# Low-rank multi-head attention with a shared expert and top-1 routed experts

A Trainium2 kernel in raw Bass, and a series of changes to it. Each change is traced through the code, then its result is given.

The kernel normalizes the input in eight chunks of 512 tokens, projects it to Q, K and V through block-diagonal low-rank factors, and adds attention, a shared expert and top-1 routed experts into `RES`. Q and K are split into three bf16 parts, written to DRAM and reloaded as stacked operands, so that bf16 matmuls approach fp32 scores, and row maxima are found ahead of the softmax. Tokens are scattered by expert into 40 slot tiles, which run through bank 7 of `PS`, the first four before the attention loop and the others in its gaps. The five engines each run one instruction stream, and hand-written counting semaphores order them and their DMAs. SBUF areas `U1` and `U2` and the PSUM banks are reused by several phases, each reuse guarded by such counts.

## The inputs

The reference program's inputs, by name, type and shape:

~~~text
L0_attn_x: float32 [4, 1024, 128]
L0_attn_Uq: float32 [8, 16, 32]
L0_attn_Vq: float32 [8, 32, 16]
L0_attn_bq: float32 [8, 16]
L0_attn_Uk: float32 [8, 16, 32]
L0_attn_Vk: float32 [8, 32, 16]
L0_attn_bk: float32 [8, 16]
L0_attn_Uv: float32 [8, 16, 32]
L0_attn_Vv: float32 [8, 32, 16]
L0_attn_bv: float32 [8, 16]
L0_ffn_ln_w: float32 [128]
L0_ffn_ln_b: float32 [128]
L0_ffn_router_w: float32 [128, 8]
L0_ffn_gate_w: float32 [8, 128, 256]
L0_ffn_up_w: float32 [8, 128, 256]
L0_ffn_down_w: float32 [8, 256, 128]
L0_ffn_sh_gate: float32 [128, 256]
L0_ffn_sh_up: float32 [128, 256]
L0_ffn_sh_down: float32 [256, 128]
~~~

## The kernel

This version passes the check below. Parts that the changes do not touch are left out, as marked.

~~~python
import concourse.bass as bass
from concourse import mybir
from contextlib import ExitStack
def build_kernel(nc, x, UqT, Vq, bq, UkT, Vk, bk, UvT, Vv, bv, ln_w, ln_b, router_w,
                 gate_w, up_w, down_w, sh_gate, sh_up, sh_down, out):
    F32, BF16 = mybir.dt.float32, mybir.dt.bfloat16
    I32, U32 = mybir.dt.int32, mybir.dt.uint32
    ALU, ACT, AX = mybir.AluOpType, mybir.ActivationFunctionType, mybir.AxisListType
    ds = bass.ds
    nc.disable_value_cache = True
    P = 128
    B, S, D = x.shape
    H, R, DH = Vq.shape
    E, _, I = gate_w.shape
    NT, TB = B * S // P, S // P
    CH = 512
    TC = CH // P
    NCH = B * S // CH
    HG = 4
    G = H // HG
    IC = I // P
    NS = -(-(B * S + E * (P - 1)) // P)
    EPS, SCALE = 1e-5, float(DH) ** -0.5
    Q_PART = (0, 0, 0, 1, 1, 2)
    K_PART = (0, 1, 2, 0, 1, 0)
    NPART, NSLOT = 3, len(Q_PART)
    KR = NSLOT * DH
    KM = KR + NPART
    VM = 32
    UPB = G * 2 * TB
    QUADS = HG * TB * 2 // 4
    LEAD = 5
    ROW = D + 2
    TILE_AT = (1, 9, 17, 25, 37, 45, 57, 69, 77, 85, 101, 109)
    STAGES = {"yx": 0, "gu": 2, "ht": 6}
    HID_AFTER = 2
    OUT_AT = (35, 67, 99, 1000)
    NM_AT = {4 * (QUADS - LEAD + 2) + 1: 1, 4 * (2 * QUADS - LEAD + 2) + 1: 2}
    PRE_AT, PRE_GAPS = (1, 6, 11, 16), 22
    PRE_STAGES = {"yx": 0, "gu": 1, "ht": 4}
    NPRE, NTB = len(PRE_AT), len(TILE_AT)
    NBT = -(-(NS - NPRE) // NTB)
    NS = NPRE + NBT * NTB
    assert NBT == B - 1 and NPRE % 2 == 0 and NTB % 2 == 0
    def uses(tile_at, stages, nm_at, out_at):
        found = [(n + d, kind, k) for k, n in enumerate(tile_at) for kind, d in stages.items()]
        found += [(n, "nm", a) for n, a in nm_at.items()] + [(n, "out", j) for j, n in enumerate(out_at)]
        found.sort()
        assert len({n for n, _, _ in found}) == len(found)
        return {n: (kind, k) for n, kind, k in found}, {(kind, k): i for i, (_, kind, k) in enumerate(found)}
    PRE_USE, PRE_IX = uses(PRE_AT, PRE_STAGES, {0: 0}, ())
    BAT_USE, BAT_IX = uses(TILE_AT, STAGES, NM_AT, OUT_AT)
    END_USE, END_IX = uses(TILE_AT[:1], {"yx": 0}, {n: a for n, a in NM_AT.items() if a == 1}, OUT_AT)
    split_scr = nc.dram_tensor("split_scr", [2, NPART, D, B * S], BF16, kind="Internal").ap()
    slot_x = nc.dram_tensor("slot_x", [(NS + 2) * P, ROW], F32, kind="Internal").ap()
    slot_y = nc.dram_tensor("slot_y", [NS * P, D], F32, kind="Internal").ap()
# ... lines 57 to 59 left out
    with ctx:
        def sb(name, shape, dt=F32):
            return ctx.enter_context(nc.sbuf_tensor(name, shape, dt))
        def sem(name):
            return ctx.enter_context(nc.semaphore(name))
        QS = sb("QS", [P, 2, H, S], BF16)
        KS = sb("KS", [P, 2, H, S], BF16)
        VALL = sb("VALL", [P, NT, H, DH + 1])
        RES = sb("RES", [P, NT, D])
        ZALL = sb("ZALL", [P, NT, ROW])
        XFT = sb("XFT", [P, B * S])
        U1 = sb("U1", [P, 7168])
        XN = U1[:, 0:1024].rearrange("p (s t d) -> p s t d", s=2, t=TC)
        XNT = U1[:, 1024:2048].rearrange("p (s n) -> p s n", s=2)
        QF = U1[:, 2048:4096].rearrange("p (s k n) -> p s k n", s=2, k=2)
        PARTS = U1[:, 4096:7168].bitcast(BF16).rearrange("p (s k a n) -> p s k a n", s=2, k=2, a=NPART)
        TH = U1[:, 0:1024].rearrange("p (c n) -> p c n", c=IC)
        HID = U1[:, 1024:3072].rearrange("p (s c n) -> p s c n", s=2, c=IC)
        PREF = U1[:, 2048:2304].rearrange("p (t e) -> p t e", t=NT)
        T128 = U1[:, 2304:2560].rearrange("p (e t) -> p e t", e=E)
        TIDX = U1[:, 2560:2560 + NS * E].rearrange("p (t e) -> p t e", t=NS)
        TOT = U1[:, 3072:3328].rearrange("p (e t) -> p e t", e=E)
        INC = U1[:, 3328:3584].rearrange("p (e t) -> p e t", e=E)
        PR = U1[:, 0:4096].rearrange("p (s j n) -> p s j n", s=4, j=2)
        VST = U1[:, 4096:6144].rearrange("p (g t j m) -> p g t j m", g=G, t=TB, j=HG)
        OSB = U1[:, 6144:6656]
        U2 = sb("U2", [P, 2308 + 256])
        FACBD = U2[:, 0:6 * G * HG * DH].rearrange(
            "p (k f g j d) -> p k f g j d", k=3, f=2, g=G, j=HG)
        THR = U2[:, 0:512].rearrange("p (s n) -> p s n", s=2)
        HR = U2[:, 512:1024].rearrange("p (s n) -> p s n", s=2)
        HRT = U2[:, 1024:1536].rearrange("p (s n) -> p s n", s=2)
        XS = U2[:, 2304:2304 + 2 * ROW].rearrange("p (s n) -> p s n", s=2)
        XET = U2[:, 1792:2048].rearrange("p (s n) -> p s n", s=2)
        OTM = U2[:, 1536:1792].rearrange("p (t h d) -> p t h d", t=TC, h=HG)
        YS = U2[:, 2048:2304].rearrange("p (s n) -> p s n", s=2)
        WGU = sb("WGU", [P, E, 2 * I])
        WD = sb("WD", [P, E, IC, D])
        SHGU = sb("SHGU", [P, 2 * I])
        SHD = sb("SHD", [P, IC, D])
        RW = sb("RW", [P, E])
        FAC = sb("FAC", [P, 3, 2, G, DH])
        BLK = sb("BLK", [P, HG * DH])
        WQKV = sb("WQKV", [P, 3, D])
        BQK = sb("BQK", [P, 2])
        LNC = sb("LNC", [P, 2])
        BVR = sb("BVR", [P, D])
        IDF = sb("IDF", [P, P])
        IDB = sb("IDB", [P, P], BF16)
        TRI = sb("TRI", [P, P])
        ONE = sb("ONE", [P, P])
        ONEB = sb("ONEB", [NPART, P], BF16)
        ST = sb("ST", [P, 4, TC, 6])
        MV = sb("MV", [P, 4, TC, 2])
        RSTD = sb("RSTD", [P, 4, TC])
        NHALF = sb("NHALF", [P, TC])
        LG = sb("LG", [P, NT, E])
        MXL = sb("MXL", [P, NT])
        OH = sb("OH", [P, NT, E])
        SCO = sb("SCO", [P, 2, NT])
        ZER = sb("ZER", [P, E * NT])
        CNT = sb("CNT", [P, E])
        NTE = sb("NTE", [P, E])
        ENDT = sb("ENDT", [P, E])
        BASE = sb("BASE", [P, E])
        TEF = sb("TEF", [P, NS])
        TEI = sb("TEI", [P, NS], I32)
        DST = sb("DST", [P, NT])
        DSTI = sb("DSTI", [P, NT], U32)
        MXP = sb("MXP", [P, 2, HG * TB, 2])
        NMF = sb("NMF", [P, 2, HG * TB])
        NMP = sb("NMP", [P, 2, TB, NPART, HG], BF16)
        NMT = U1[0:NPART * HG, 6656:7168].bitcast(BF16)
        REC = sb("REC", [P, TC, HG])
        PS = ctx.enter_context(nc.psum_tensor("PS", [P, 8, CH], F32))
        x_in = [sem(f"x_in{s}") for s in range(2)]
        w_in, w2_in, w3_in, consts = sem("w_in"), sem("w2_in"), sem("w3_in"), sem("consts")
        fac_bd, wqkv_ps, wqkv_ready = sem("fac_bd"), sem("wqkv_ps"), sem("wqkv_ready")
        var_done, rstd_done = sem("var_done"), sem("rstd_done")
        pool_past = sem("pool_past")
        dve_steps, pool_steps = sem("dve_steps"), sem("pool_steps")
        xn_done, z_done, res_done = (sem(n) for n in ("xn_done", "z_done", "res_done"))
        xnT_ps, xnT_ev, qkv_ps, qk_ev, v_ev = (sem(n) for n in ("xnT_ps", "xnT_ev", "qkv_ps", "qk_ev", "v_ev"))
        zT_ps, xfT_ev, lg_ps = (sem(n) for n in ("zT_ps", "xfT_ev", "lg_ps"))
        rest_done, part1_done, parts_done = sem("rest_done"), sem("part1_done"), sem("parts_done")
        parts_out = [sem(f"parts_out{s}") for s in range(2)]
        stack_in = sem("stack_in")
        sh_gu, sh_th, sh_h, sh_y, sh_add = (sem(n) for n in ("sh_gu", "sh_th", "sh_h", "sh_y", "sh_add"))
        mxl_done, tanh_done, score_done, oh_done, rank_ps, place_done = (sem(n) for n in (
            "mxl_done", "tanh_done", "score_done", "oh_done", "rank_ps", "place_done"))
        tile_expert = sem("tile_expert")
        zero_out, scat_out = sem("zero_out"), sem("scat_out")
        xs_in = [sem(f"xs_in{s}") for s in range(2)]
        ys_out = [sem(f"ys_out{s}") for s in range(2)]
        tile_th, tile_h = sem("tile_th"), sem("tile_h")
        yg_in, routed_add = sem("yg_in"), sem("routed_add")
        a_ps, a_max, nm_done, nm_in = (sem(n) for n in ("a_ps", "a_max", "nm_done", "nm_in"))
        misc_ps, misc_read = sem("misc_ps"), sem("misc_read")
        s_ps, p_done, pv_done, o_ev, o_done = (sem(n) for n in ("s_ps", "p_done", "pv_done", "o_ev", "o_done"))
        ones_in, vst_done, out_stored = sem("ones_in"), sem("vst_done"), sem("out_stored")
        block = ctx.enter_context(nc.Block())
        N_W = 12
        N_W2, N_W3 = 3, 2 + IC
        N_STACK = 2 * NSLOT
        def misc(b, ix):
            return ix if b is None else b * len(BAT_IX) + (len(PRE_IX) + ix)
        def tile(b, k):
            return k if b is None else b * NTB + (NPRE + k)
        class Steps:
            def __init__(self, eng, s):
                self.eng, self.sem, self.n = eng, s, 0
            def done(self, ins):
                self.n += 1
                ins.then_inc(self.sem, 1)
                self.eng.wait_ge(self.sem, self.n)
        @block.sync
        def _(sp):
            def load_x(b, s):
                t = ds(b * (2 * TC) + s * TC, TC)
                sp.dma_start(RES[:, t, :], x_t[:, t, :]).then_inc(x_in[s], 16)
            load_x(0, 0)
            load_x(0, 1)
            for k, (u, v) in enumerate(((UqT, Vq), (UkT, Vk), (UvT, Vv))):
                sp.dma_start(FAC[:, k, 0, :, :], v.rearrange("(g h) r d -> (h r) g d", g=G)).then_inc(w_in, 16)
                sp.dma_start(FAC[:, k, 1, :, :], u.rearrange("(g h) r d -> (h r) g d", g=G)).then_inc(w_in, 16)
            for k, t in enumerate((bq, bk)):
                sp.dma_start(BQK[:, k:k + 1], t.rearrange("h (d o) -> (h d) o", o=1)).then_inc(w_in, 16)
            sp.dma_start(BVR[:, :], bv.rearrange("h d -> (h d)").partition_broadcast(P)).then_inc(w_in, 16)
            for k, t in enumerate((ln_w, ln_b)):
                sp.dma_start(LNC[:, k:k + 1], t.rearrange("(d o) -> d o", o=1)).then_inc(w_in, 16)
            sp.dma_start(RW[:, :], router_w).then_inc(w_in, 16)
            for b in range(1, B):
                for s in range(2):
# ... lines 193 to 195 left out
            sp.dma_start(slot_x.rearrange("(p a) d -> p a d", p=P),
                         ZER[:, 0:ROW].unsqueeze(1).to_broadcast([P, NS + 2, ROW])).then_inc(zero_out, 16)
            sp.dma_start(KS[KR:KM, :, :, :].rearrange("p a h t -> p (a h t)").rearrange("p (n m) -> p n m", m=P),
                         ONEB[:, :].unsqueeze(1).to_broadcast([NPART, 2 * H * S // P, P])).then_inc(ones_in, 16)
            def load_stack(b, par):
                for slot in range(NSLOT):
                    rows = slice(slot * DH, (slot + 1) * DH)
                    for k, (T, part) in enumerate(((QS, Q_PART), (KS, K_PART))):
                        src = split_scr[k, part[slot], :, ds(b * S, S)].rearrange("(h d) t -> d h t", h=H)
                        sp.dma_start(T[rows, par, :, :], src).then_inc(stack_in, 16)
# ... lines 206 to 225 left out
            def load_rows(b, k):
                sp.dma_start(XS[:, k % 2, :], slot_x[ds(tile(b, k) * P, P), :]).then_inc(xs_in[k % 2], 16)
            def follow(b, use, ix):
                for kind, k in use.values():
# ... lines 230 to 232 left out
                    if kind == "yx" and (b is not None or k):
                        sp.wait_ge(misc_read, misc(b, ix[kind, k] + 1))
                        sp.dma_start(slot_y[ds(tile(b, k - 1) * P, P), :], YS[:, (k - 1) % 2, :]).then_inc(ys_out[(k - 1) % 2], 16)
                    if kind == "nm":
                        sp.wait_ge(misc_read, misc(b, ix[kind, k] + 1))
# ... lines 238 to 254 left out
            for qh in range(2):
                sp.wait_ge(o_done, (B - 1) * 4 + 3 + qh)
                t = slice((B - 1) * TB + qh * TC, (B - 1) * TB + (qh + 1) * TC)
                sp.dma_start(out_t[:, t, :], RES[:, t, :]).then_inc(out_stored, 16)
            sp.wait_ge(out_stored, 16 * (B + 1))
        @block.gpsimd
        def _(pool):
            o = Steps(pool, pool_steps)
            nc.gpsimd.memset(ZER[:, :], 0.0)
            nc.gpsimd.memset(ONEB[:, :], 1.0).then_inc(consts, 1)
            nc.gpsimd.memset(IDF[:, :], 0.0)
            nc.gpsimd.memset(NHALF[:, :], -0.5)
            nc.gpsimd.memset(IDB[:, :], 0.0)
            o.done(nc.gpsimd.memset(ONE[:, :], 1.0))
            for m in (IDF, IDB):
                nc.gpsimd.affine_select(out=m[:, :], in_=m[:, :], compare_op=ALU.not_equal, fill=1.0,
                                        base=0, pattern=[[-1, P]], channel_multiplier=1)
            nc.gpsimd.affine_select(out=TRI[:, :], in_=ONE[:, :], compare_op=ALU.is_gt, fill=0.0,
                                    base=0, pattern=[[1, P]], channel_multiplier=-1).then_inc(consts, 1)
            mask = BLK[:, :].rearrange("p (j d) -> p j d", j=HG)
            o.done(nc.gpsimd.affine_select(out=mask, in_=ONE[:, 0:HG * DH].rearrange("p (j d) -> p j d", j=HG),
                                           compare_op=ALU.is_ge, fill=0.0, base=0,
                                           pattern=[[-R, HG], [0, DH]], channel_multiplier=1))
            o.done(nc.gpsimd.affine_select(out=mask, in_=mask, compare_op=ALU.is_ge, fill=0.0, base=R - 1,
                                           pattern=[[R, HG], [0, DH]], channel_multiplier=-1))
            NF = 6 * G
            pool.wait_ge(w_in, 16 * N_W)
            nc.gpsimd.tensor_tensor(FACBD[:, :, :, :, :, :].rearrange("p k f g j d -> p (k f g) j d"),
                                    FAC[:, :].rearrange("p k f g d -> p (k f g) d").unsqueeze(2).to_broadcast([P, NF, HG, DH]),
                                    mask.unsqueeze(1).to_broadcast([P, NF, HG, DH]), ALU.mult).then_inc(fac_bd, 1)
            nc.gpsimd.memset(VALL[:, :, :, DH:DH + 1], 1.0)
            def root(v, slot):
                pool.wait_ge(var_done, v + 1)
                nc.gpsimd.tensor_tensor(RSTD[:, slot, :], RSTD[:, slot, :], NHALF[:, :], ALU.pow).then_inc(rstd_done, 1)
            root(0, 0)
            for n in range(NCH + 1):
                if n + 1 < NCH:
                    root(2 * n + 1, (n + 1) % 2)
                if n < NCH:
                    root(2 * n + (2 if n + 1 < NCH else 1), 2 + n % 2)
                    t = slice(n * TC, (n + 1) * TC)
                    pool.wait_ge(xn_done, n + 1)
                    nc.gpsimd.tensor_tensor(RES[:, t, :], RES[:, t, :], XN[:, n % 2], ALU.add).then_inc(res_done, 1)
                if n:
                    s = (n - 1) % 2
                    pool.wait_ge(part1_done, n)
                    nc.gpsimd.tensor_tensor(PARTS[:, s, :, 2, :], QF[:, s], PARTS[:, s, :, 1, :],
                                            ALU.subtract).then_inc(parts_done, 1)
            pool.wait_ge(parts_done, NCH)
            nc.gpsimd.iota(PREF[:, :, :], pattern=[[0, NT], [-1, E]], base=E, channel_multiplier=0,
                           allow_small_or_imprecise_dtypes=True)
            nc.gpsimd.iota(T128[:, :, :], pattern=[[0, E], [P, NT]], base=0, channel_multiplier=0,
                           allow_small_or_imprecise_dtypes=True)
            nc.gpsimd.iota(TIDX[:, :, :], pattern=[[1, NS], [0, E]], base=0, channel_multiplier=0,
                           allow_small_or_imprecise_dtypes=True).then_inc(consts, 1)
            pool.wait_ge(place_done, 1)
            pool.wait_ge(zero_out, 16)
            for t in range(NT):
                pool.indirect_dma_start(out=slot_x[:, :], out_offset=bass.IndirectOffsetOnAxis(ap=DSTI[:, t:t + 1], axis=0),
                                        in_=ZALL[:, t, :], in_offset=None).then_inc(scat_out, 16)
            for s in range(2):
                pool.wait_ge(parts_out[s], 16 * 2 * B)
            pool.wait_ge(v_ev, NCH)
            o.done(nc.gpsimd.memset(U1[:, 4096:6144], 0.0))
            def stage_v(b, g):
                nc.gpsimd.tensor_copy(VST[:, g, :, :, 0:DH + 1],
                                      VALL[:, ds(b * TB, TB), g * HG:(g + 1) * HG, :]).then_inc(vst_done, 1)
            stage_v(0, 0)
            stage_v(0, 1)
            with pool.Fori(0, B - 1) as b:
                for g in range(G):
                    pool.wait_ge(pv_done, b * UPB + ((g + 1) * (UPB // G)))
                    pool.sem_inc(pool_past, 1)
                    stage_v(b + 1, g)
            for s in range(2):
                pool.wait_ge(ys_out[s], 16 * (NS // 2))
            pool.wait_ge(scat_out, 16 * NT)
            def gather(t0, t1):
                for t in range(t0, t1):
                    pool.indirect_dma_start(out=ZALL[:, t, 0:D], out_offset=None, in_=slot_y[:, :],
                                            in_offset=bass.IndirectOffsetOnAxis(ap=DSTI[:, t:t + 1], axis=0)).then_inc(yg_in, 16)
            def add(t0, t1):
                nc.gpsimd.tensor_tensor(RES[:, t0:t1, :], RES[:, t0:t1, :], ZALL[:, t0:t1, 0:D], ALU.add).then_inc(routed_add, 1)
            gather(NT - TB, NT)
            pool.wait_ge(yg_in, 16 * TB)
            pool.wait_ge(sh_add, NCH)
            add(NT - TB, NT)
            gather(0, NT - TB)
            pool.wait_ge(yg_in, 16 * NT)
            pool.wait_ge(o_done, 4 * (B - 1))
            add(0, NT - TB)
        @block.scalar
        def _(act):
            act.wait_ge(consts, 1)
            nc.scalar.activation(REC[:, 0, 0:1], ZER[:, 0:1], ACT.Exp)
            act.wait_ge(w_in, 16 * N_W)
            for n in range(NCH + 1):
                s, z = n % 2, (n - 1) % 2
                if n < NCH:
                    act.wait_ge(xnT_ps, n + 1)
                    if n >= 2:
                        act.wait_ge(qkv_ps, n - 1)
                    nc.scalar.activation(XNT[:, s, :], PS[:, 0, :], ACT.Copy).then_inc(xnT_ev, 1)
                if n:
                    act.wait_ge(rest_done, n)
                    nc.scalar.activation(PARTS[:, z, :, 1, :], QF[:, z], ACT.Copy).then_inc(part1_done, 1)
                if n < NCH:
                    act.wait_ge(qkv_ps, n + 1)
                    if n >= 2:
                        act.wait_ge(parts_done, n - 1)
                        act.wait_ge(parts_out[s], 32 * (n // 2))
                    for k in range(2):
                        nc.scalar.activation(QF[:, s, k, :], PS[:, 2 + k, :], ACT.Identity, bias=BQK[:, k:k + 1])
                        last = nc.scalar.activation(PARTS[:, s, k, 0, :], PS[:, 2 + k, :], ACT.Identity, bias=BQK[:, k:k + 1])
                    last.then_inc(qk_ev, 1)
                if n:
                    act.wait_ge(zT_ps, n)
                    nc.scalar.activation(XFT[:, (n - 1) * CH:n * CH], PS[:, 1, :], ACT.Identity, bias=LNC[:, 1:2],
                                         scale=LNC[:, 0:1]).then_inc(xfT_ev, 1)
            act.wait_ge(mxl_done, 1)
            nc.scalar.activation(SCO[:, 0, :], MXL[:, :], ACT.Tanh, scale=0.5).then_inc(tanh_done, 1)
            for k in range(NCH * IC):
                act.wait_ge(sh_gu, k + 1)
                nc.scalar.activation(TH[:, k % IC, :], PS[:, k % IC, :], ACT.Tanh, scale=0.5).then_inc(sh_th, 1)
            def read_misc(b, use, ix, gaps):
                for n in gaps:
                    kind, k = use.get(n, (None, None))
                    s = (k or 0) % 2
                    if kind in ("yx", "gu", "ht", "nm"):
                        act.wait_ge(misc_ps, misc(b, ix[kind, k] + 1))
                    if kind == "yx":
                        if b is not None or k:
                            if tile(b, k) >= 3:
                                act.wait_ge(ys_out[1 - s], (tile(b, k) - 1) // 2 * 16)
                            nc.scalar.activation(YS[:, 1 - s, :], PS[:, 7, 0:D], ACT.Copy)
                        nc.scalar.activation(XET[:, s, :], PS[:, 7, D:D + P], ACT.Identity, bias=LNC[:, 1:2],
                                             scale=LNC[:, 0:1]).then_inc(misc_read, 1)
                    if kind == "gu":
                        nc.scalar.activation(THR[:, s, :], PS[:, 7, 0:I], ACT.Tanh, scale=XS[:, s, D:D + 1]).then_inc(tile_th, 1)
                    if kind == "ht":
                        nc.scalar.activation(HRT[:, s, :], PS[:, 7, 0:I], ACT.Copy).then_inc(misc_read, 1)
                    if kind == "nm":
                        if b is not None:
                            act.wait_ge(nm_in, b * (2 * 16 * NPART) + (k * (16 * NPART)))
                        nc.scalar.activation(NMT[:, :], PS[0:NPART * HG, 7, :].bitcast(BF16), ACT.Copy).then_inc(misc_read, 1)
            def o_evacuate(b, j):
                act.wait_ge(pv_done, b * UPB + ((j + 1) * TB))
                if b * 4 + j:
                    act.wait_ge(o_done, b * 4 + j)
                nc.scalar.activation(OSB[:, :], PS[:, 6, :], ACT.Copy).then_inc(o_ev, 1)
            def exp(b, u, hp):
                act.wait_ge(s_ps, b * (2 * UPB) + (u * 2 + hp + 1))
                if b * UPB + u >= 2:
                    act.wait_ge(pv_done, b * UPB + u - 1)
                nc.scalar.activation(PR[:, (u % 2) * 2 + hp], PS[:, 2 * hp:2 * hp + 2, :], ACT.Exp,
                                     scale=SCALE).then_inc(p_done, 1)
            def batch(b, use, ix):
                exp(b, 0, 0)
                exp(b, 0, 1)
                for u in range(UPB):
                    if u % TB == 0 and u:
                        o_evacuate(b, u // TB - 1)
                    if u + 1 < UPB:
                        exp(b, u + 1, 0)
                    read_misc(b, use, ix, (4 * u, 4 * u + 1))
                    if u + 1 < UPB:
                        exp(b, u + 1, 1)
                    read_misc(b, use, ix, (4 * u + 2, 4 * u + 3))
                o_evacuate(b, 2 * G - 1)
            for s in range(2):
                act.wait_ge(parts_out[s], 16 * 2 * B)
            act.wait_ge(sh_add, NCH)
            read_misc(None, PRE_USE, PRE_IX, range(PRE_GAPS))
            for b in range(B - 1):
                batch(b, BAT_USE, BAT_IX)
            batch(B - 1, END_USE, END_IX)
        @block.vector
        def _(dve):
            o = Steps(dve, dve_steps)
            o.done(nc.vector.memset(WQKV[:, :, :], 0.0))
            def moments(src, s):
                for j in range(TC):
                    last = nc.vector.bn_stats(ST[:, s, j, :], src(j))
                o.done(last)
                for j in range(TC):
                    last = nc.vector.bn_aggr(MV[:, s, j, :], ST[:, s, j, :])
                o.done(last)
                nc.vector.tensor_scalar(RSTD[:, s, :], MV[:, s, :, 1], EPS, None, ALU.add).then_inc(var_done, 1)
            def normalize(src, dst, s):
                for j in range(TC):
                    last = nc.vector.tensor_scalar(dst(j), src(j), MV[:, s, j, 0:1], RSTD[:, s, j:j + 1],
                                                   ALU.subtract, ALU.mult)
                return last
            dve.wait_ge(wqkv_ps, 1)
            for g in range(G):
# ... lines 450 to 455 left out
            def x_moments(c):
                dve.wait_ge(x_in[c % 2], 16 * (c // 2 + 1))
                moments(x_tile(c), c % 2)
            x_moments(0)
            for n in range(NCH + 1):
# ... lines 461 to 463 left out
                if n < NCH:
                    dve.wait_ge(rstd_done, 2 * n if n else 1)
                    if n >= 2:
                        dve.wait_ge(xnT_ps, n - 1)
# ... lines 468 to 472 left out
                if n:
                    dve.wait_ge(qk_ev, z + 1)
                    nc.vector.tensor_tensor(QF[:, z % 2], QF[:, z % 2], PARTS[:, z % 2, :, 0, :], ALU.subtract).then_inc(rest_done, 1)
                    dve.wait_ge(rstd_done, min(2 * z + 3, 2 * NCH))
                    normalize(xn_tile(z), lambda j: ZALL[:, z * TC + j, 0:D], 2 + z % 2).then_inc(z_done, 1)
                    dve.wait_ge(qkv_ps, z + 1)
# ... lines 479 to 484 left out
            per_t = lambda v: v.unsqueeze(2).to_broadcast([P, NT, E])
            dve.wait_ge(lg_ps, NCH)
            dve.wait_ge(consts, 3)
            o.done(nc.vector.tensor_copy(LG[:, :, :], PS[:, 6, 0:NT * E].rearrange("p (t e) -> p t e", t=NT)))
# ... lines 489 to 521 left out
            o.done(nc.vector.tensor_reduce(TEF[:, :], TIDX[:, :, :], AX.X, ALU.add))
            nc.vector.tensor_scalar(TEI[:, :], TEF[:, :], float(E - 1), None, ALU.min).then_inc(tile_expert, 1)
            def row_max(first, slot, row, j):
                dve.wait_ge(a_ps, first + (j + 1))
                nc.vector.tensor_reduce(MXP[:, slot, row, j % 2:j % 2 + 1], PS[:, 4 + j % 2, :], AX.X, ALU.max).then_inc(a_max, 1)
            dve.wait_ge(res_done, NCH)
            JC = 4 * QUADS // NCH
            def hidden(c, i):
                dve.wait_ge(sh_th, c * IC + i + 1)
                if c >= 2:
                    dve.wait_ge(sh_y, c - 1)
                o.done(nc.vector.scalar_tensor_tensor(HID[:, c % 2, i, :], TH[:, i, :], 1.0, PS[:, i, :], ALU.add, ALU.mult))
                nc.vector.scalar_tensor_tensor(HID[:, c % 2, i, :], HID[:, c % 2, i, :], 0.5, PS[:, IC + i, :], ALU.mult,
                                               ALU.mult).then_inc(sh_h, 1)
            def add_shared(c):
                dve.wait_ge(sh_y, c + 1)
                t = slice(c * TC, (c + 1) * TC)
                nc.vector.tensor_tensor(RES[:, t, :], RES[:, t, :], PS[:, 6 + c % 2, :].rearrange("p (t d) -> p t d", t=TC),
                                        ALU.add).then_inc(sh_add, 1)
            for c in range(NCH):
                def maxima(j0, j1):
                    for j in range(c * JC + j0, c * JC + j1):
                        row_max(0, 0, j // 2, j)
# ... lines 545 to 552 left out
            def block(b, n):
                ahead, j = divmod(n + 4 * (QUADS + LEAD), 4 * QUADS) if b is not None else (1, n)
                first = (0 if b is None else b * (8 * QUADS)) + ahead * (4 * QUADS)
                row_max(first, ahead % 2, j // 2, j)
                if j == 4 * QUADS - 1:
                    finalize(b * 2 + ahead, ahead % 2)
            def finalize(i, slot):
                dve.wait_ge(a_max, (i + 1) * (4 * QUADS))
                if i >= 2:
                    dve.wait_ge(nm_in, (i - 1) * (16 * NPART))
# ... lines 563 to 571 left out
            def tile_hidden(b, k):
                s = k % 2
                dve.wait_ge(tile_th, tile(b, k) + 1)
                o.done(nc.vector.scalar_tensor_tensor(HR[:, s, :], THR[:, s, :], 1.0, PS[:, 7, 0:I], ALU.add, ALU.mult))
                nc.vector.scalar_tensor_tensor(HR[:, s, :], HR[:, s, :], XS[:, s, D + 1:D + 2], PS[:, 7, I:2 * I], ALU.mult,
                                               ALU.mult).then_inc(misc_read, 1)
            def output(b, j, ix):
                g, qh = divmod(j, 2)
# ... lines 580 to 584 left out
                nc.vector.tensor_tensor(OTM[:, :, :, :], o_t[:, :, :, 0:DH],
                                        REC[:, :, :].unsqueeze(3).to_broadcast([P, TC, HG, DH]), ALU.mult).then_inc(misc_read, 1)
                dve.wait_ge(misc_read, misc(b, ix["out", j] + 1))
                dst = RES[:, ds(b * TB + qh * TC, TC), g * HG * DH:(g + 1) * HG * DH]
                nc.vector.tensor_tensor(dst, dst, OTM[:, :, :, :].rearrange("p t h d -> p t (h d)"),
                                        ALU.add).then_inc(o_done, 1)
            def batch(b, last, use, ix, tile_at):
                for n in range(4 * UPB):
                    if not last or n + 4 * (QUADS + LEAD) < 8 * QUADS:
                        block(b, n)
                    kind, k = use.get(n - HID_AFTER, (None, None))
                    if kind == "gu":
                        tile_hidden(b, k)
                    if kind == "out":
                        output(b, k, ix)
                output(b, 2 * G - 1, ix)
# ... lines 601 to 611 left out
        def _(pe):
            mm = nc.tensor.matmul
            pe.wait_ge(fac_bd, 1)
            GD = HG * DH
            for k in range(3):
# ... lines 617 to 623 left out
            def logits(c):
                pe.wait_ge(xfT_ev, c + 1)
                for t in range(c * TC, (c + 1) * TC):
                    last = mm(PS[:, 6, t * E:(t + 1) * E], XFT[:, t * P:(t + 1) * P], RW[:, :], start=True, stop=True)
                last.then_inc(lg_ps, 1)
# ... lines 629 to 663 left out
            def block_of_scores(par, head, j, first):
                qt, kh = j // 2 % TB, j % 2
                if first + j >= 2:
                    pe.wait_ge(a_max, first + j - 1)
                mm(PS[:, 4 + kh, :], QS[0:KR, par, head, qt * P:(qt + 1) * P],
                   KS[0:KR, par, head, kh * CH:(kh + 1) * CH], start=True, stop=True).then_inc(a_ps, 1)
# ... lines 670 to 672 left out
            JC = 4 * QUADS // NCH
            def gate_up(c, i):
                if c:
                    pe.wait_ge(sh_h, (c - 1) * IC + i + 1)
                for j in (i, IC + i):
                    last = mm(PS[:, j, :], SHGU[:, j * P:(j + 1) * P], XFT[:, c * CH:(c + 1) * CH], start=True, stop=True)
                last.then_inc(sh_gu, 1)
            def down(c):
                pe.wait_ge(sh_h, (c + 1) * IC)
                if c >= 2:
                    pe.wait_ge(sh_add, c - 1)
                for j in range(TC):
                    for i in range(IC):
                        last = mm(PS[:, 6 + c % 2, j * D:(j + 1) * D], HID[:, c % 2, i, j * P:(j + 1) * P], SHD[:, i, :],
                                  start=(i == 0), stop=(i == IC - 1))
                last.then_inc(sh_y, 1)
            for c in range(NCH):
                def score_blocks(j0, j1):
                    for j in range(c * JC + j0, c * JC + j1):
                        block_of_scores(0, j // (2 * TB), j, 0)
# ... lines 693 to 700 left out
            def block(b, n):
                ahead, j = divmod(n + 4 * (QUADS + LEAD), 4 * QUADS) if b is not None else (1, n)
                first = (0 if b is None else b * (8 * QUADS)) + ahead * (4 * QUADS)
                if ahead % 2 == 0 and j == 0:
                    pe.wait_ge(stack_in, b * (16 * N_STACK) + (ahead // 2 + 1) * (16 * N_STACK))
                par = 0 if b is None else (b + ahead // 2) % 2
                block_of_scores(par, ahead % 2 * HG + j // (2 * TB), j, first)
            experts = {}
            def load_expert(t):
                if t < NS:
                    experts[t] = pe.value_load(TEI[0:1, t:t + 1], min_val=0, max_val=E - 1)
            def write_misc(b, use, ix, n):
                if n not in use:
                    return
                kind, k = use[n]
                s = k % 2
                if b is not None or ix[kind, k]:
                    pe.wait_ge(misc_read, misc(b, ix[kind, k]))
                if kind == "yx":
                    if b is not None or k:
                        expert = experts.pop(tile(b, k) - 1)
                        for i in range(IC):
                            mm(PS[:, 7, 0:D], HRT[:, 1 - s, i * P:(i + 1) * P], WD[:, expert, i, :],
                               start=(i == 0), stop=(i == IC - 1))
                    pe.wait_ge(xs_in[s], (tile(b, k) // 2 + 1) * 16)
                    last = nc.tensor.transpose(PS[:, 7, D:D + P], XS[:, s, 0:D], IDF[:, :])
                if kind == "gu":
                    mm(PS[:, 7, :], XET[:, s, :], WGU[:, experts[tile(b, k)], :], start=True, stop=True).then_inc(misc_ps, 1)
                    load_expert(tile(b, k) + 1)
                    return
                if kind == "ht":
                    for i in range(IC):
                        last = nc.tensor.transpose(PS[:, 7, i * P:(i + 1) * P], HR[:, s, i * P:(i + 1) * P], IDF[:, :])
                if kind == "nm":
                    pe.wait_ge(nm_done, (0 if b is None else b * 2) + (k + 1))
                    rows = PS[0:NPART * HG, 7, :].bitcast(BF16)
                    for t in range(TB):
# ... lines 738 to 744 left out
            def scores(b, u, hp):
                g, qh, kt = u // (2 * TB), u // TB % 2, u % TB
                if qh == 0 and kt == 0 and hp == 0:
                    pe.wait_ge(nm_in, b * (2 * 16 * NPART) + ((g + 1) * (16 * NPART)))
                if u:
                    pe.wait_ge(p_done, b * (2 * UPB) + (2 * u + hp - 1))
                for j in range(2):
                    head = g * HG + 2 * hp + j
                    last = mm(PS[:, 2 * hp + j, :], KS[0:KM, b % 2, head, kt * P:(kt + 1) * P],
                              QS[0:KM, b % 2, head, qh * CH:(qh + 1) * CH], start=True, stop=True)
                last.then_inc(s_ps, 1)
# ... lines 756 to 769 left out
            def batch(b, last, use, ix):
                scores(b, 0, 0)
                scores(b, 0, 1)
                for u in range(UPB):
                    for gap in range(4):
                        if gap < 2 and u + 1 < UPB:
                            scores(b, u + 1, gap)
                        if gap >= 2:
                            values(b, u, gap - 2)
                        n = 4 * u + gap
                        if not last or n + 4 * (QUADS + LEAD) < 8 * QUADS:
                            block(b, n)
                        write_misc(b, use, ix, n)
                write_misc(b, use, ix, OUT_AT[-1])
            pe.wait_ge(ones_in, 16)
            pe.wait_ge(sh_add, NCH)
            pe.wait_ge(tile_expert, 1)
            pe.wait_ge(w3_in, 16 * N_W3)
# ... lines 788 to 795 left out
_INS = ["x", "Uq", "Vq", "bq", "Uk", "Vk", "bk", "Uv", "Vv", "bv", "ln_w", "ln_b", "router_w",
        "gate_w", "up_w", "down_w", "sh_gate", "sh_up", "sh_down"]
def kernel(**inputs):
# ... lines 799 to 804 left out
    for name in _INS:
# ... lines 806 to 811 left out
        args.append(nc.dram_tensor(f"in_{name}_dram", a.shape, _mybir.dt.from_np(a.dtype), kind="ExternalInput").ap())
    dt = _mybir.dt.from_np(_np.dtype("float32"))
    args.append(nc.dram_tensor("out_0_dram", (4, 1024, 128), dt, kind="ExternalOutput").ap())
# ... lines 815 to 818 left out
~~~

## The check

Each version is built for the chip and then run in the instruction-level simulator with its race detector on. The run must end, and the outputs must be finite and agree with the reference within bounds. A version can fail by a data race (a PSUM bank conflict among them), a semaphore race, a deadlock, NaN or inf, wrong values, a read of memory that it has not written, or a refusal by the build. The simulator fills memory that was never written with NaN and refuses most reads of bytes that still belong to an earlier tile.

## Change 1, to the kernel above

~~~diff
--- before.py
+++ after.py
@@ -373,13 +373,10 @@
                                          scale=LNC[:, 0:1]).then_inc(xfT_ev, 1)
             act.wait_ge(mxl_done, 1)
             nc.scalar.activation(SCO[:, 0, :], MXL[:, :], ACT.Tanh, scale=0.5).then_inc(tanh_done, 1)
-            for k in range(NCH * IC):
-                act.wait_ge(sh_gu, k + 1)
-                nc.scalar.activation(TH[:, k % IC, :], PS[:, k % IC, :], ACT.Tanh, scale=0.5).then_inc(sh_th, 1)
             def read_misc(b, use, ix, gaps):
                 for n in gaps:
                     kind, k = use.get(n, (None, None))
-                    s = (k or 0) % 2
+                    s = tile(b, k or 0) % 2
                     if kind in ("yx", "gu", "ht", "nm"):
                         act.wait_ge(misc_ps, misc(b, ix[kind, k] + 1))
                     if kind == "yx":
@@ -423,8 +420,13 @@
                 o_evacuate(b, 2 * G - 1)
             for s in range(2):
                 act.wait_ge(parts_out[s], 16 * 2 * B)
+            for n in range(4 * NCH):
+                c, gap = divmod(n, 4)
+                if gap < IC:
+                    act.wait_ge(sh_gu, c * IC + gap + 1)
+                    nc.scalar.activation(TH[:, gap, :], PS[:, gap, :], ACT.Tanh, scale=0.5).then_inc(sh_th, 1)
+                read_misc(None, PRE_USE, PRE_IX, (n,))
             act.wait_ge(sh_add, NCH)
-            read_misc(None, PRE_USE, PRE_IX, range(PRE_GAPS))
             for b in range(B - 1):
                 batch(b, BAT_USE, BAT_IX)
             batch(B - 1, END_USE, END_IX)
~~~

The change moves the Act engine's shared-expert `Tanh` loop behind the `parts_out` waits, interleaves it with the first `read_misc` steps, and derives the slot `s` from `tile`. Two things are to be checked: whether PE can post each `misc_ps` count awaited by `read_misc` without `sh_th` increments that Act issues later, and whether bank 7 of `PS` is never shared unordered between `down`, `add_shared` and those steps.

Act's new loop starts with `c` = 0 and `gap` = 0: it waits for `sh_gu` 1, runs one `Tanh`, posts `sh_th` 1, and enters `read_misc(None, PRE_USE, PRE_IX, (0,))`. `PRE_USE` holds `nm` at gap 0 with index 0, so Act waits there for `misc_ps` 1. PE posts `misc_ps` in `write_misc`, which is defined below the loop over `c`, and PE's batches stand behind `pe.wait_ge(sh_add, NCH)`, a count of 8.

The second `Tanh` is queued behind that wait, so `sh_th` stays at 1. DVE's `hidden(0, 1)` needs `sh_th` 2, which leaves `sh_h` at 1. PE's `down(0)` needs `sh_h` 2, so `sh_y` and `sh_add` stay at 0 and PE never reaches `write_misc`. Act waits for PE, PE for DVE, and DVE for Act: the circle is closed.

On bank 7, `down` and `add_shared` use it for odd `c`, and PE's wait for eight adds precedes the batches. `tile(None, k)` is `k`, and in a batch `tile(b, k)` is `k` plus the even number 12b + 4, so `s` is unchanged. Neither matters, because no engine gets that far.

Verdict: it deadlocks.

Result: the version deadlocked.

~~~text
DeadlockException: Deadlock detected!
simulate(): machine quiescent with 64 timeline(s) still parked — deadlock:
  core 0 I-1109: parked on SemWait { wait: SyncWait { sync_type: semaphore, id: 161, ant_name: Some("pv_done"), wait_mode: sem_ge_reg, wait_value: None, wait_reg: Some("Pool_tmp_1106") }, receive_overhead_ns: 8 }
  core 0 I-1365: parked on SemWait { wait: SyncWait { sync_type: semaphore, id: 157, ant_name: Some("misc_ps"), wait_mode: sem_ge_imm, wait_value: Some(1), wait_reg: None }, receive_overhead_ns: 8 }
  core 0 I-1367: parked on DeviceAcquire { device: Engine { engine: Activation, component: WAIT_STAGE }, role: OTHER, parts: DeviceParts { mask: 65535, mode: 0 } }
  core 0 I-1369: parked on DeviceAcquire { device: Engine { engine: Activation, component: WAIT_STAGE }, role: OTHER, parts: DeviceParts { mask: 65535, mode: 0 } }
[cut]
~~~

## Change 2, to the kernel above

~~~diff
--- before.py
+++ after.py
@@ -136,7 +136,7 @@
         w_in, w2_in, w3_in, consts = sem("w_in"), sem("w2_in"), sem("w3_in"), sem("consts")
         fac_bd, wqkv_ps, wqkv_ready = sem("fac_bd"), sem("wqkv_ps"), sem("wqkv_ready")
         var_done, rstd_done = sem("var_done"), sem("rstd_done")
-        pool_past = sem("pool_past")
+        dve_past, pool_past = sem("dve_past"), sem("pool_past")
         dve_steps, pool_steps = sem("dve_steps"), sem("pool_steps")
         xn_done, z_done, res_done = (sem(n) for n in ("xn_done", "z_done", "res_done"))
         xnT_ps, xnT_ev, qkv_ps, qk_ev, v_ev = (sem(n) for n in ("xnT_ps", "xnT_ev", "qkv_ps", "qk_ev", "v_ev"))
@@ -161,17 +161,29 @@
         N_W = 12
         N_W2, N_W3 = 3, 2 + IC
         N_STACK = 2 * NSLOT
+        FREE = 1
+        A_FREE = 2
         def misc(b, ix):
             return ix if b is None else b * len(BAT_IX) + (len(PRE_IX) + ix)
         def tile(b, k):
             return k if b is None else b * NTB + (NPRE + k)
+        def tile_pair(b, k):
+            return k // 2 if b is None else b * (NTB // 2) + (NPRE + k) // 2
+        GATE, UP = slice(0, IC), slice(IC, 2 * IC)
         class Steps:
             def __init__(self, eng, s):
-                self.eng, self.sem, self.n = eng, s, 0
+                self.eng, self.sem, self.n, self.off = eng, s, 0, 0
             def done(self, ins):
                 self.n += 1
                 ins.then_inc(self.sem, 1)
-                self.eng.wait_ge(self.sem, self.n)
+                self.eng.wait_ge(self.sem, self.off + self.n)
+            def enter(self, i, k):
+                self.off, self.mark, self.k = i * k, self.n, k
+            def leave(self, times):
+                assert self.n - self.mark == self.k, self.n - self.mark
+                self.n, self.off = self.mark + self.k * times, 0
+        def quads_of(u):
+            return divmod(u + QUADS + LEAD, QUADS)
         @block.sync
         def _(sp):
             def load_x(b, s):
@@ -722,7 +734,7 @@
                         for i in range(IC):
                             mm(PS[:, 7, 0:D], HRT[:, 1 - s, i * P:(i + 1) * P], WD[:, expert, i, :],
                                start=(i == 0), stop=(i == IC - 1))
-                    pe.wait_ge(xs_in[s], (tile(b, k) // 2 + 1) * 16)
+                    pe.wait_ge(xs_in[s], tile_pair(b, k) * 16 + 16)
                     last = nc.tensor.transpose(PS[:, 7, D:D + P], XS[:, s, 0:D], IDF[:, :])
                 if kind == "gu":
                     mm(PS[:, 7, :], XET[:, s, :], WGU[:, experts[tile(b, k)], :], start=True, stop=True).then_inc(misc_ps, 1)
~~~

The change adds a semaphore, some constants and helpers, gives `Steps` an offset with `enter` and `leave`, and writes PE's `xs_in` target through `tile_pair`. Two things are to be checked: whether `tile_pair(b, k) * 16 + 16` is the `xs_in[s]` count that the load of that tile's `XS` rows completes, and whether `self.off + self.n` in `done` equals the increments posted at every call.

`load_rows` copies tile `tile(b, k)` into `XS[:, k % 2, :]` and posts 16 on `xs_in[k % 2]`. `NPRE` is 4 and `NTB` is 12, both asserted even, so `k` and the tile number share a parity. Tile t is therefore number t // 2 + 1 on its semaphore. `tile_pair` gives `k // 2` before the batches and 6b + (4 + k) // 2 inside them, which is t // 2 each time. For b = 1 and k = 3 the tile is 19 and the target is 9 * 16 + 16 = 160, the count of the ten odd tiles 1 to 19. The wait keeps its number.

`off` starts at 0 and is assigned only in `enter` and `leave`. `Steps` had neither method before, so no existing line can call them, and the diff adds no call. `self.off + self.n` is `self.n`, raised by one for each increment that `done` posts. Pool's four `done` calls stand outside its `Fori`.

Nothing waits on `dve_past`. With it the kernel allocates 68 semaphores, and the Trainium skill's overview gives a core 256.

Verdict: it passes the check.

Result: the version passed the check.

## Change 3, to the kernel above

~~~diff
--- before.py
+++ after.py
@@ -327,7 +327,7 @@
                     pool.sem_inc(pool_past, 1)
                     stage_v(b + 1, g)
             for s in range(2):
-                pool.wait_ge(ys_out[s], 16 * (NS // 2))
+                pool.wait_ge(ys_out[s], 16 * ((NS + 1 - s) // 2))
             pool.wait_ge(scat_out, 16 * NT)
             def gather(t0, t1):
                 for t in range(t0, t1):
@@ -347,7 +347,6 @@
         def _(act):
             act.wait_ge(consts, 1)
             nc.scalar.activation(REC[:, 0, 0:1], ZER[:, 0:1], ACT.Exp)
-            act.wait_ge(w_in, 16 * N_W)
             for n in range(NCH + 1):
                 s, z = n % 2, (n - 1) % 2
                 if n < NCH:
@@ -360,6 +359,8 @@
                     nc.scalar.activation(PARTS[:, z, :, 1, :], QF[:, z], ACT.Copy).then_inc(part1_done, 1)
                 if n < NCH:
                     act.wait_ge(qkv_ps, n + 1)
+                    if n == 0:
+                        act.wait_ge(w_in, 16 * N_W)
                     if n >= 2:
                         act.wait_ge(parts_done, n - 1)
                         act.wait_ge(parts_out[s], 32 * (n // 2))
~~~

The change rewrites the Pool engine's `ys_out` target per parity and moves the Act engine's `w_in` wait from its start to after the first `qkv_ps` wait. Two things are to be checked: whether every Act read of `BQK` and `LNC` comes after the moved `w_in` wait, and whether `16 * ((NS + 1 - s) // 2)` equals the total that the `slot_y` stores post on `ys_out[s]`.

`w_in` collects 12 loads: six into `FAC`, two into `BQK`, one into `BVR`, two into `LNC` and one into `RW`, so its target is 192. Before the moved wait Act runs the `REC` warm-up on `ZER` and the copy of `PS[:, 0, :]` into `XNT`, and neither takes an operand from those tensors. The first read of `BQK` is the `QF` activation at n = 0, below the new `if n == 0:` wait in the same stream. The first read of `LNC` writes `XFT` under `if n:`, one trip later, and `read_misc` comes after the whole loop. The count is posted by DMAs that SP issues without waiting for Act, so the later wait can always be met.

With `NS` = 40 the new target uses 41 // 2 = 20 for s = 0 and 40 // 2 = 20 for s = 1. SP's `yx` step stores tile `tile(b, k - 1)` and posts 16 on `ys_out[(k - 1) % 2]`. `NPRE` and `NTB` are even, so tiles 0 to 39 give 20 stores per parity. Both targets are 320, which is also 16 * (40 // 2).

Verdict: it passes the check.

Result: the version passed the check.

## Change 4, to the kernel above

~~~diff
--- before.py
+++ after.py
@@ -277,19 +277,22 @@
                                            pattern=[[-R, HG], [0, DH]], channel_multiplier=1))
             o.done(nc.gpsimd.affine_select(out=mask, in_=mask, compare_op=ALU.is_ge, fill=0.0, base=R - 1,
                                            pattern=[[R, HG], [0, DH]], channel_multiplier=-1))
-            NF = 6 * G
-            pool.wait_ge(w_in, 16 * N_W)
-            nc.gpsimd.tensor_tensor(FACBD[:, :, :, :, :, :].rearrange("p k f g j d -> p (k f g) j d"),
-                                    FAC[:, :].rearrange("p k f g d -> p (k f g) d").unsqueeze(2).to_broadcast([P, NF, HG, DH]),
-                                    mask.unsqueeze(1).to_broadcast([P, NF, HG, DH]), ALU.mult).then_inc(fac_bd, 1)
             nc.gpsimd.memset(VALL[:, :, :, DH:DH + 1], 1.0)
             def root(v, slot):
                 pool.wait_ge(var_done, v + 1)
                 nc.gpsimd.tensor_tensor(RSTD[:, slot, :], RSTD[:, slot, :], NHALF[:, :], ALU.pow).then_inc(rstd_done, 1)
+            def block_diagonal_factors():
+                NF = 6 * G
+                pool.wait_ge(w_in, 16 * N_W)
+                nc.gpsimd.tensor_tensor(FACBD[:, :, :, :, :, :].rearrange("p k f g j d -> p (k f g) j d"),
+                                        FAC[:, :].rearrange("p k f g d -> p (k f g) d").unsqueeze(2).to_broadcast([P, NF, HG, DH]),
+                                        mask.unsqueeze(1).to_broadcast([P, NF, HG, DH]), ALU.mult).then_inc(fac_bd, 1)
             root(0, 0)
             for n in range(NCH + 1):
                 if n + 1 < NCH:
                     root(2 * n + 1, (n + 1) % 2)
+                if n == 0:
+                    block_diagonal_factors()
                 if n < NCH:
                     root(2 * n + (2 if n + 1 < NCH else 1), 2 + n % 2)
                     t = slice(n * TC, (n + 1) * TC)
~~~

The change wraps the Pool engine's `FACBD` product in `block_diagonal_factors` and calls it after the first two `root` calls instead of before them. Two things are to be checked: whether the `var_done` counts awaited by those two `root` calls can be posted before `fac_bd` is incremented, and whether the product still reads `FAC` and `mask` only after the loads and selects that write them have completed.

Pool now meets `root(0, 0)` before the product, and `root(0, 0)` opens with `pool.wait_ge(var_done, 1)`. `var_done` is posted by `moments` on DVE. DVE's stream runs the `WQKV` memset and then `dve.wait_ge(wqkv_ps, 1)`; its first `moments` call, through `x_moments(0)`, stands below that wait. `wqkv_ps` announces the weight products that PE forms in PSUM, and PE's stream opens with `pe.wait_ge(fac_bd, 1)`. `fac_bd` is posted only by the `FACBD` product.

The circle is therefore complete: Pool holds `fac_bd` at 0 until `var_done` is 1, DVE holds `var_done` at 0 until `wqkv_ps` is 1, and PE holds `wqkv_ps` at 0 until `fac_bd` is 1. The second call, `root(1, 1)`, asks for `var_done` 2 and would block in the same way, but Pool stops at the first. Act waits for `xnT_ps`, which PE cannot post either.

The operands of the product are safe. `w_in` 192 still precedes the read of `FAC`, and both selects into `mask` are closed by `o.done` higher in the Pool stream. The product is simply never reached.

Verdict: it deadlocks.

Result: the version deadlocked.

~~~text
DeadlockException: Deadlock detected!
simulate(): machine quiescent with 65 timeline(s) still parked — deadlock:
  core 0 I-1253: parked on SemWait { wait: SyncWait { sync_type: semaphore, id: 117, ant_name: Some("xnT_ps"), wait_mode: sem_ge_imm, wait_value: Some(1), wait_reg: None }, receive_overhead_ns: 8 }
  core 0 I-1255: parked on DeviceAcquire { device: Engine { engine: Activation, component: WAIT_STAGE }, role: OTHER, parts: DeviceParts { mask: 65535, mode: 0 } }
  core 0 I-1256: parked on DeviceAcquire { device: Engine { engine: Activation, component: WAIT_STAGE }, role: OTHER, parts: DeviceParts { mask: 65535, mode: 0 } }
  core 0 I-1257: parked on DeviceAcquire { device: Engine { engine: Activation, component: WAIT_STAGE }, role: OTHER, parts: DeviceParts { mask: 65535, mode: 0 } }
[cut]
~~~

## Change 5, on top of change 2

~~~diff
--- before.py
+++ after.py
@@ -734,7 +734,7 @@
                         for i in range(IC):
                             mm(PS[:, 7, 0:D], HRT[:, 1 - s, i * P:(i + 1) * P], WD[:, expert, i, :],
                                start=(i == 0), stop=(i == IC - 1))
-                    pe.wait_ge(xs_in[s], tile_pair(b, k) * 16 + 16)
+                    pe.wait_ge(xs_in[s], (tile(b, k) // 2 + 1) * 16)
                     last = nc.tensor.transpose(PS[:, 7, D:D + P], XS[:, s, 0:D], IDF[:, :])
                 if kind == "gu":
                     mm(PS[:, 7, :], XET[:, s, :], WGU[:, experts[tile(b, k)], :], start=True, stop=True).then_inc(misc_ps, 1)
~~~

The change writes PE's `xs_in` wait target with `tile(b, k) // 2 + 1` in place of `tile_pair`, leaving that helper defined. Two things are to be checked: whether `(tile(b, k) // 2 + 1) * 16` is the `xs_in[s]` count reached when that tile's rows are in `XS`, and whether `s = k % 2` selects the same semaphore and slot as `load_rows` for every `b`.

PE's transpose reads `XS[:, s, 0:D]`, which `load_rows` fills while posting 16 per tile on `xs_in[k % 2]`. The new target takes t = `tile(b, k)`, halves it rounding down, adds one and multiplies by 16. For b = 0 and k = 0, t is 4 and the target is 48, the three even tiles 0, 2 and 4. For b = 0 and k = 11, t is 15 and the target is 128, the eight odd tiles 1 to 15. The closing batch has b = 3 and k = 0, so t is 40 and the target is 336; `slot_x` has `NS + 2` = 42 tiles of rows. `tile_pair` gives 2, 7 and 20 there, and times 16 plus 16 these are the same targets.

`write_misc` sets `s = k % 2`, and `load_rows` indexes both `XS` and `xs_in` with `k % 2`, so semaphore and slot agree for the same `k`. A batch starts at tile 12b + 4, an even number for every `b`, so this parity is also the tile's and the count above runs over the right tiles. `tile_pair` stays defined and emits nothing.

Verdict: it passes the check.

Result: the version passed the check.
